# A change to a kernel

A Trainium2 kernel in raw Bass. Each change is traced through the code before it is run; then its result is given, and at the end why.

## The inputs

From the reference program:

~~~python
kernel_name = 'mk_gps_d1_gnn_r8_9b27e5'
~~~

The reference program's inputs, by name, type and shape:

~~~text
x: float32 [12500, 256]
src: int32 [200000]
dst: int32 [200000]
edge_type_8: int32 [200000]
edge_weight: float32 [200000]
L0_gnn_weight: float32 [8, 256, 256]
L0_gnn_root: float32 [256, 256]
L0_gnn_bias: float32 [256]
L0_mix_wq: float32 [256, 256]
L0_mix_bq: float32 [256]
L0_mix_wk: float32 [256, 256]
L0_mix_bk: float32 [256]
L0_mix_wv: float32 [256, 256]
L0_mix_bv: float32 [256]
L0_mix_wo: float32 [256, 256]
L0_mix_bo: float32 [256]
L0_ffn_router_w1: float32 [256, 128]
L0_ffn_router_b1: float32 [128]
L0_ffn_router_w2: float32 [128, 6]
L0_ffn_router_b2: float32 [6]
L0_ffn_expert_w1: float32 [6, 256, 256]
L0_ffn_expert_b1: float32 [6, 256]
L0_ffn_expert_w2: float32 [6, 256, 256]
L0_ffn_expert_b2: float32 [6, 256]
L0_ffn_expert_w3: float32 [6, 256, 256]
L0_ffn_expert_b3: float32 [6, 256]
~~~

## The kernel

This version passes the check below. Parts that the changes do not touch are left out, as marked.

~~~python
import concourse.bass as bass
from concourse import mybir
from concourse.alu_op_type import AluOpType as ALU
from contextlib import ExitStack
F32 = mybir.dt.float32
F32R = mybir.dt.float32r
I32 = mybir.dt.int32
ACT = mybir.ActivationFunctionType
AX = mybir.AxisListType
N, C, E, REL = 12500, 256, 200000, 8
HEADS, EXPERTS = 8, 6
P = 128
KC = C // P
NT = P
SUB = 4
NS = SUB * NT
SUPER = -(-N // NS)
# ... lines 18 to 21 left out
BT = 4
BE = BT * P
# ... lines 24 to 36 stand in the diff
LN_EPS = 1e-5
DEN_EPS = 1e-6
def gps_layer(nc, x, src, dst, etype, ew, g_w, g_root, g_b, wq, bq, wk, bk, wv, bv, wo, bo,
              r_w1, r_b1, r_w2, r_b2, e_w1, e_b1, e_w2, e_b2, e_w3, e_b3, out):
    assert BLOCKS >= REAL_BLOCKS and E == ROWS * LIN and LAST_T == 2
# ... lines 42 to 48 stand in the diff
    with whole:
        def sbuf(scope, name, shape, dt=F32):
            return scope.enter_context(nc.sbuf_tensor(name, shape, dt))
        def psum(scope, name, shape=(P, 512)):
            return scope.enter_context(nc.psum_tensor(name, list(shape), F32))
        def sem(name):
            return whole.enter_context(nc.semaphore(name))
        ident = sbuf(whole, "ident", [P, P])
        head_mask = sbuf(whole, "head_mask", [P, P])
        iota_w = sbuf(whole, "iota_w", [P, P])
        eps_ln = sbuf(whole, "eps_ln", [P, 1])
# ... lines 60 to 71 stand in the diff
        with pa:
# ... lines 73 to 107 left out
            lin_w = sbuf(pa, "lin_w", [P, LIN])
            lin_df = lin_d[:, :].bitcast(F32)[0:ROWS, :]
            lin_tf = lin_t[:, :].bitcast(F32)[0:ROWS, :]
# ... lines 111 to 129 stand in the diff
            edge_r = sbuf(pa, "edge_r", [REL, 4, P])
            lnk = sbuf(pa, "lnk", [REL, 5, P + 1])
            worst = sbuf(pa, "worst", [P, 3])
# ... lines 133 to 143 left out
            proj_done, z_done, e_done, kf_done, kv_acc, kv_zero = (
                sem(n) for n in ("proj_done", "z_done", "e_done", "kf_done", "kv_acc", "kv_zero"))
            y_mm, y_ev, w_hi_set, w_split = (sem(n) for n in ("y_mm", "y_ev", "w_hi_set", "w_split"))
            wkv_in, wr_in, small_in, bkv_in, rows_in_e, lin_in = (
# ... lines 148 to 164 stand in the diff
                def load(s):
# ... lines 166 to 172 left out
                def store_xt(s):
                    sp.wait_ge(lo_set, KC * (s + 1))
                    sp.dma_start(xt_tab[s, :, :], xhl[:, s % 2, :, :, :].bitcast(F32).rearrange("p h k n -> p (h k n)")
# ... lines 176 to 191 stand in the diff
                for u in range(TILES_N):
# ... lines 193 to 198 left out
                    if u == 67:
                        sp.wait_ge(seg_set, 1)
# ... lines 201 to 215 stand in the diff
                                 yst[0:rows, u % 2, :, :].rearrange("p r c -> p (r c)")).then_inc(y_out[u % 2], 16)
# ... lines 217 to 222 stand in the diff
                    act.dma_start(wr_raw[:, k, :, :], g_w[:, k * P:(k + 1) * P, :].rearrange("r p n -> p r n")
# ... lines 224 to 246 left out
                def high(s):
                    act.wait_ge(tr_done, s + 1)
                    if s >= 2:
                        act.wait_ge(xt_out[s % 2], 16 * (s // 2))
                    W = tiles_of(s) * NT
                    for k in range(KC):
                        act.activation(xhl[:, s % 2, 0, k, 0:W], tb[k][:, 0:W], ACT.Copy).then_inc(hi_set, 1)
# ... lines 254 to 293 left out
            def _(pool):
# ... lines 295 to 307 left out
                pool.iota(send[:, :], pattern=[[0, 1]], base=NT, channel_multiplier=NT,
# ... lines 309 to 314 stand in the diff
                disorder = pool.value_load(flag_row[0:1, 0:1], min_val=0, max_val=1 << 24)
# ... lines 316 to 325 left out
            def _(dve):
# ... lines 327 to 363 left out
                def by_tile(n, dest, c):
                    nb = P if c < 3 else LAST
                    turned(n, dest[:, c * BE:c * BE + nb * BT].rearrange("p (b q) -> p q b", q=BT),
                           misc[:, :].rearrange("p (q b) -> p q b", q=BT)[:, :, 0:nb])
# ... lines 368 to 372 left out
                def tiles_of_nodes(part):
# ... lines 374 to 391 left out
                    if part == 3:
                        dve.tensor_scalar(some[:, :], lohi[:, 1:2], 1.0, None, ALU.min)
# ... lines 394 to 406 stand in the diff
                        dve.drain()
# ... lines 408 to 459 left out
                def count_all_pairs():
                    disorder = dve.value_load(flag_row[0:1, 0:1], min_val=0, max_val=1 << 24)
                    with dve.If(disorder > 0):
# ... lines 463 to 466 left out
                        with dve.Fori(0, ROWS):
# ... lines 468 to 478 left out
                            dve.sem_inc(brute_used, 1)
                def edges(u):
                    if u == 1:
                        dve.wait_ge(misc_full, M_BIAS + 1)
# ... lines 483 to 498 stand in the diff
                            dve.tensor_reduce(vmm[:, i, :, :].rearrange("p c q -> p (c q)"), by_q, AX.X, op)
                        dve.drain()
# ... lines 501 to 515 stand in the diff
                        dve.memset(same[:, LIN:LIN + 1], 0.0)
                        dve.tensor_tensor(same[0:ROWS, 1:LIN], lin_df[:, 1:LIN], lin_df[:, 0:LIN - 1], ALU.is_equal)
                    if u == 8:
# ... lines 519 to 536 stand in the diff
                        for i, col in ((0, 0), (1, LIN - 1)):
# ... lines 538 to 546 left out
                    if 21 <= u < 25:
                        dve.drain()
# ... lines 549 to 555 stand in the diff
                                          AX.X, ALU.max)
                        dve.tensor_copy(more_row[:, :], misc[0:1, P:P + TROWS]).then_inc(misc_free, 1)
# ... lines 558 to 572 left out
                    if u == 56 + 2 * REL:
# ... lines 574 to 580 stand in the diff
                    if 75 <= u < 79:
# ... lines 582 to 592 stand in the diff
                scales(0)
                dve.wait_ge(w_hi_set, 1)
                dve.tensor_tensor(wkv_lo[:, :, :], wkv_raw, wkv_hi[:, :, :].bitcast(F32), ALU.subtract).then_inc(w_split, 1)
# ... lines 596 to 628 left out
            def _(pe):
# ... lines 630 to 642 left out
                def kv_sum(u):
                    n = NT if u < TILES_N - 1 else LAST_ROWS
                    pe.wait_ge(kf_done, u + 1)
                    for k in range(KC):
# ... lines 647 to 666 stand in the diff
                        pe.wait_ge(vmm_done, n + 1)
                        pe.wait_ge(misc_free, M_VMM + n)
                        for q in range(BT):
# ... lines 670 to 681 stand in the diff
                        pe.wait_ge(misc_free, M_ENDS)
# ... lines 683 to 690 left out
                    if u == 54:
                        pe.wait_ge(fills_done, 1)
                        pe.wait_ge(misc_free, M_FILL)
                        for i in range(2):
# ... lines 695 to 704 stand in the diff
# ... lines 705 to 732 left out
        pc = ExitStack()
        with pc:
# ... lines 735 to 776 left out
            with ExitStack() as px:
                ring = sbuf(px, "ring", [P, SLOTS, PT, C])
# ... lines 779 to 795 stand in the diff
# ... lines 796 to 802 left out
            def sums(t):
                return acc[:, t * C:(t + 1) * C]
# ... lines 805 to 837 left out
            LOOP = layout(loop_items, 0, {"act": 0, "dve": 0})
# ... lines 839 to 848 left out
            y_ready, y_stored, xc_in, x1_in = (sem(n) for n in ("y_ready", "y_stored", "xc_in", "x1_in"))
            ft_hi_set, h_lo_set = (sem(n) for n in ("ft_hi_set", "h_lo_set"))
            w_in = [sem(f"w{i}_in") for i in range(3)]
# ... lines 852 to 862 stand in the diff
                return (i + 1) * M + plan[kind, arg][1]
            def done(i, plan, kind, arg):
                _, _, eng, c = plan[kind, arg]
# ... lines 866 to 882 stand in the diff
# ... lines 883 to 893 left out
                def load_w(i, w, into):
# ... lines 895 to 901 stand in the diff
# ... lines 902 to 909 left out
# ... lines 910 to 915 stand in the diff
                    load_x1(s + 1)
                    store(s)
                sp.wait_ge(*done(SUPER - 2, LOOP, "w3", (0, 1)))
# ... lines 919 to 925 left out
                sp.wait_ge(y_stored, 16 * (SUPER + 2))
# ... lines 927 to 971 stand in the diff
# ... lines 972 to 976 left out
                def queries(i, plan):
                    for m in range(KC):
                        b = take(i, plan, "q", m)
                        act.activation(eq[:, m, :], b[:, 0:NS], ACT.Exp, bias=bias_t[:, BQ + m:BQ + m + 1])
# ... lines 981 to 993 stand in the diff
                    T = tiles(plan)
                    W = T * NT
                    more = plan is LOOP
# ... lines 997 to 1020 left out
                    for e in range(EXPERTS):
# ... lines 1022 to 1031 left out
                        if e == 1:
                            gone(act.activation(gate_t[:, 0:W], take(i, plan, "gt", 0)[0:8, 0:W], ACT.Copy))
# ... lines 1034 to 1041 stand in the diff
                act.dma_start(rw2_sb[:, :], r_w2).then_inc(small_c, 16)
# ... lines 1043 to 1063 left out
            def _(dve):
# ... lines 1065 to 1084 left out
                def denominators(i, plan):
# ... lines 1086 to 1091 left out
                    dve.tensor_copy(rden_c[:, :, :].rearrange("p t (h d) -> p (t h) d", h=HEADS),
                                    rden[:, :, :].rearrange("p t h -> p (t h)").unsqueeze(2)
                                    .to_broadcast([P, SUB * HEADS, C // HEADS])).then_inc(rden_ready, 1)
                def attention(i, plan):
                    for k in range(KC):
# ... lines 1097 to 1136 stand in the diff
                    dve.reg_add(xpasses, xpasses, 16)
# ... lines 1138 to 1193 left out
                def iteration(i, plan):
# ... lines 1195 to 1239 left out
                    for e in range(EXPERTS):
# ... lines 1241 to 1250 left out
                        if more and e == 2:
# ... lines 1252 to 1258 stand in the diff
                            dve.drain()
# ... lines 1260 to 1267 left out
                        if e == 1:
                            dve.drain()
                            for h in range(T // 2):
                                b = take(i, plan, "b3", h)
                                gone(dve.tensor_tensor(y[:, 2 * h:2 * h + 2, :],
                                                       b[:, :].rearrange("p (t c) -> p t c", t=2),
                                                       y[:, 2 * h:2 * h + 2, :], ALU.add))
# ... lines 1275 to 1281 stand in the diff
                            dve.sem_inc(y_ready, 1)
# ... lines 1283 to 1302 left out
            def _(pe):
# ... lines 1304 to 1355 left out
                def turn(i, plan):
                    for k in range(KC):
# ... lines 1358 to 1360 left out
                            last = pe.transpose(b[:, t * NT:(t + 1) * NT], xn[:, t, k * P:(k + 1) * P], ident[:, :])
# ... lines 1362 to 1373 stand in the diff
                    into = acc[:, bass.ds(t * C, C)]
                    pe.matmul(into, xsel[:, :], xhi[:, :], start=False, stop=False, skip_group_check=True)
                    pe.matmul(into, xsel[:, :], xlo[:, :], start=False, stop=False, skip_group_check=True
                              ).then_inc(xrows_used, 1)
# ... lines 1378 to 1505 left out
~~~

## The check

Each version is built for the chip and then run in the instruction-level simulator with its race detector on. The run must end, and the outputs must be finite and agree with the reference within bounds. A version can fail by a data race, a semaphore race, a deadlock, NaN or inf, wrong values, a read of memory that it has not written, or a refusal by the build. The simulator fills memory that was never written with NaN and refuses most reads of bytes that still belong to an earlier tile.

## Change 1, to the kernel above

~~~diff
--- before.py
+++ after.py
@@ -24,13 +24,16 @@
 REAL_BLOCKS = -(-E // BE)
 BLOCKS = 400
 TILES = BLOCKS * BT
-TROWS = SUB * (SUPER + 1)
+TROWS = SUB * SUPER
 ROWS, LIN = 125, 1600
 PART = LIN // 4
-RANGE = 18
-PT = 6
-PARTS = SUB * RANGE // PT
-SLOTS = 3
+RANGE = 17
+SIZES = (6, 6, 5)
+PT = max(SIZES)
+PARTS = SUB * len(SIZES)
+SLOTS, BUFS = 4, 3
+PAD = (RANGE + 1) * P
+NOWHERE = 1.0e9
 AHEAD_W3 = {0: 3, 1: 4, 2: 5, 3: 7, 4: 9, 5: 11}
 BESIDE_W3 = {2: 6, 3: 8, 4: 10}
 YB = 4
@@ -42,7 +45,8 @@
     y_tab = nc.dram_tensor("y_tab", [N * REL, C], F32).ap()
     xt_tab = nc.dram_tensor("xt_tab", [SUPER, P, 2 * KC * NS], F32).ap()
     seg_tab = nc.dram_tensor("seg_tab", [E], F32).ap()
-    coef_tab = nc.dram_tensor("coef_tab", [E], F32).ap()
+    etab = nc.dram_tensor("etab", [E + PAD, 3], F32).ap()
+    dpad = nc.dram_tensor("dpad", [-(-E // P), P], I32).ap()
     def tiles_of(s):
         return SUB if s < SUPER - 1 else LAST_T
     whole = ExitStack()
@@ -60,12 +64,9 @@
         BQ, RB1, EB1, EB2, NB = 0, 2, 3, 15, 27
         bias_t = sbuf(whole, "bias_t", [P, 32])
         out_bias = sbuf(whole, "out_bias", [P, C])
-        dst_t = sbuf(whole, "dst_t", [P, TILES])
-        coef_t = sbuf(whole, "coef_t", [P, TILES])
-        idx_t = sbuf(whole, "idx_t", [P, TILES], I32)
         lo_row = sbuf(whole, "lo_row", [1, TROWS], I32)
         more_row = sbuf(whole, "more_row", [1, TROWS], I32)
-        any_row = sbuf(whole, "any_row", [1, SUPER + 1], I32)
+        any_row = sbuf(whole, "any_row", [1, SUPER], I32)
         kv_bd = sbuf(whole, "kv_bd", [P, KC, P])
         ksum_h = sbuf(whole, "ksum_h", [P, KC, HEADS // KC])
         pa = ExitStack()
@@ -111,19 +112,28 @@
             is_r = lin_df
             same = sbuf(pa, "same", [P, LIN + 1])
             seg = sbuf(pa, "seg", [P, LIN])
-            crow = sbuf(pa, "crow", [P, BC, BE])
             vmm = sbuf(pa, "vmm", [P, 2, BC, BT])
             diag = sbuf(pa, "diag", [P, 2, BT, P])
             vmax_b = rows_f[:, 0, :, :].rearrange("p c k -> p (c k)")[:, 0:TILES]
             vmin_b = rows_f[:, 1, :, :].rearrange("p c k -> p (c k)")[:, 0:TILES]
             over = rows_f[:, 2, :, :].rearrange("p c k -> p (c k)")[:, 0:TILES]
-            cand = crow[:, :, :].rearrange("p c k -> p (c k)")[:, 0:TILES]
             bid = sbuf(pa, "bid", [P, TILES])
             sstart = sbuf(pa, "sstart", [P, 1])
             send = sbuf(pa, "send", [P, 1])
             lohi = sbuf(pa, "lohi", [P, 2])
             some = sbuf(pa, "some", [P, 1])
-            any_f = sbuf(pa, "any_f", [1, SUPER + 1])
+            any_f = sbuf(pa, "any_f", [1, SUPER])
+            tile_i = sbuf(pa, "tile_i", [P, 2], I32)
+            two_i = sbuf(pa, "two_i", [P, 2, P], I32)
+            two_f = sbuf(pa, "two_f", [P, 2, P])
+            inside = sbuf(pa, "inside", [P, 2, P])
+            place = sbuf(pa, "place", [P, 2, P])
+            near = sbuf(pa, "near", [P, 2])
+            pad3 = sbuf(pa, "pad3", [P, RANGE + 1, 3])
+            lin_s = sbuf(pa, "lin_s", [P, LIN], I32)
+            lin3 = sbuf(pa, "lin3", [P, LIN, 3])
+            lin3_i = lin3[:, :, :].bitcast(I32)
+            cand = lin_s[:, :].bitcast(F32)[:, 0:TILES]
             ends = sbuf(pa, "ends", [P, 4, REL])
             cols8 = sbuf(pa, "cols8", [P, 2, REL])
             fb_in8 = sbuf(pa, "fb_in8", [P, 2, REL])
@@ -148,17 +158,18 @@
                 sem(n) for n in ("wkv_in", "wr_in", "small_in", "bkv_in", "rows_in_e", "lin_in"))
             pads_set, ident_set, consts_set, misc_full, misc_free = (
                 sem(n) for n in ("pads_set", "ident_set", "consts_set", "misc_full", "misc_free"))
-            rows_done, vmm_done, row_ready, ends_done, worst_done, fills_done, seg_set, seg_out, acc_done = (
-                sem(n) for n in ("rows_done", "vmm_done", "row_ready", "ends_done", "worst_done", "fills_done",
+            vmm_done, row_ready, ends_done, worst_done, fills_done, seg_set, seg_out, acc_done = (
+                sem(n) for n in ("vmm_done", "row_ready", "ends_done", "worst_done", "fills_done",
                                  "seg_set", "seg_out", "acc_done"))
-            flag_set, brute_used, brute_in, coef_set, coef_out, crow_in, crow_free = (
-                sem(n) for n in ("flag_set", "brute_used", "brute_in", "coef_set", "coef_out", "crow_in", "crow_free"))
+            flag_set, brute_used, brute_in, coef_set, etab_out = (
+                sem(n) for n in ("flag_set", "brute_used", "brute_in", "coef_set", "etab_out"))
+            dpad_out, tile_set, two_in, pad3_set = (sem(n) for n in ("dpad_out", "tile_set", "two_in", "pad3_set"))
             flat_n = 3 * P * BE
             def by_block(a):
                 return a[0:flat_n].rearrange("(c p k) -> p c k", p=P, k=BE)
             def by_row(a):
                 return a.rearrange("(p k) -> p k", k=LIN)
-            M_BIAS, M_DST, M_IDX, M_VMM, M_ROW, M_ENDS, M_WORST, M_FILL, M_COEF = 0, 1, 5, 9, 17, 18, 19, 20, 21
+            M_BIAS, M_VMM, M_ROW, M_ENDS, M_WORST, M_FILL = 0, 1, 9, 10, 11, 12
             block = pa.enter_context(nc.Block())
             @block.sync
             def _(sp):
@@ -176,16 +187,24 @@
                                  ).then_inc(xt_out[s % 2], 16)
                 load(0)
                 sp.wait_ge(pads_set, 1)
-                for i, a in enumerate((dst, etype, src)):
-                    sp.dma_start(rows_i[:, i, 0:3, :], by_block(a)).then_inc(rows_in_e, 16)
-                    sp.dma_start(rows_i[0:FULL, i, 3, :],
-                                 a[flat_n:flat_n + FULL * BE].rearrange("(p k) -> p k", k=BE)).then_inc(rows_in_e, 16)
-                    sp.dma_start(rows_i[FULL:FULL + 1, i, 3, 0:REST],
-                                 a[E - REST:E].rearrange("(p k) -> p k", p=1)).then_inc(rows_in_e, 16)
+                sp.dma_start(rows_i[:, 0, 0:3, :], by_block(dst)).then_inc(rows_in_e, 16)
+                sp.dma_start(rows_i[0:FULL, 0, 3, :],
+                             dst[flat_n:flat_n + FULL * BE].rearrange("(p k) -> p k", k=BE)).then_inc(rows_in_e, 16)
+                sp.dma_start(rows_i[FULL:FULL + 1, 0, 3, 0:REST],
+                             dst[E - REST:E].rearrange("(p k) -> p k", p=1)).then_inc(rows_in_e, 16)
                 sp.dma_start(rows_i[FULL:FULL + 1, 0, 3, REST:BE],
                              dst[E - (BE - REST):E].rearrange("(p k) -> p k", p=1)).then_inc(rows_in_e, 16)
-                for a, into in ((dst, lin_d), (etype, lin_t), (ew, lin_w)):
+                for a, into in ((dst, lin_d), (etype, lin_t), (ew, lin_w), (src, lin_s)):
                     sp.dma_start(into[0:ROWS, :], by_row(a)).then_inc(lin_in, 16)
+                whole_tiles = E // P
+                sp.dma_start(dpad[0:whole_tiles, :].rearrange("(a t) k -> a (t k)", a=2),
+                             dst[0:whole_tiles * P].rearrange("(a k) -> a k", a=2)).then_inc(dpad_out, 16)
+                for h in range(2):
+                    sp.dma_start(dpad[whole_tiles:whole_tiles + 1, h * (P // 2):(h + 1) * (P // 2)],
+                                 dst[E - P // 2:E].rearrange("(a k) -> a k", a=1)).then_inc(dpad_out, 16)
+                sp.wait_ge(pad3_set, 2)
+                sp.dma_start(etab[E:E + PAD, :].rearrange("(p k) c -> p (k c)", p=P),
+                             pad3[:, :, :].rearrange("p k c -> p (k c)")).then_inc(etab_out, 16)
                 sp.wait_ge(w_split, 1)
                 load(1)
                 store_xt(0)
@@ -201,15 +220,8 @@
                         sp.dma_start(by_row(seg_tab), seg[0:ROWS, :]).then_inc(seg_out, 16)
                     if u == 80:
                         sp.wait_ge(coef_set, 1)
-                        sp.dma_start(by_row(coef_tab), lin_w[0:ROWS, :]).then_inc(coef_out, 16)
-                    if u == 82:
-                        sp.wait_ge(coef_out, 16)
-                        sp.wait_ge(crow_free, 1)
-                        sp.dma_start(crow[:, 0:3, :], by_block(coef_tab)).then_inc(crow_in, 16)
-                        sp.dma_start(crow[0:FULL, 3, :],
-                                     coef_tab[flat_n:flat_n + FULL * BE].rearrange("(p k) -> p k", k=BE)).then_inc(crow_in, 16)
-                        sp.dma_start(crow[FULL:FULL + 1, 3, 0:REST],
-                                     coef_tab[E - REST:E].rearrange("(p k) -> p k", p=1)).then_inc(crow_in, 16)
+                        sp.dma_start(etab[0:E, :].rearrange("(p k) c -> p (k c)", k=LIN),
+                                     lin3[0:ROWS, :, :].rearrange("p k c -> p (k c)")).then_inc(etab_out, 16)
                     sp.wait_ge(y_ev, YB * (u + 1))
                     rows = NT if u < TILES_N - 1 else LAST_ROWS
                     sp.dma_start(y_tab.rearrange("(n r) c -> n (r c)", r=REL)[u * NT:u * NT + rows, :],
@@ -217,6 +229,7 @@
                 for i in range(2):
                     sp.wait_ge(y_out[i], 16 * ((TILES_N + 1 - i) // 2))
                     sp.wait_ge(xt_out[i], 16 * ((SUPER + 1 - i) // 2))
+                sp.wait_ge(etab_out, 32)
             @block.scalar
             def _(act):
                 for k in range(KC):
@@ -309,6 +322,15 @@
                           allow_small_or_imprecise_dtypes=True)
                 pool.iota(bid[:, :], pattern=[[1, TILES]], base=0, channel_multiplier=0,
                           allow_small_or_imprecise_dtypes=True).then_inc(consts_set, 1)
+                pool.memset(pad3[:, :, 0:1].bitcast(I32), 0)
+                pool.memset(pad3[:, :, 2:3], 0.0).then_inc(pad3_set, 1)
+                pool.memset(pad3[:, :, 1:2], NOWHERE).then_inc(pad3_set, 1)
+                pool.wait_ge(tile_set, 1)
+                pool.wait_ge(dpad_out, 48)
+                for i in range(2):
+                    pool.indirect_dma_start(out=two_i[:, i, :], out_offset=None, in_=dpad[:, :],
+                                            in_offset=bass.IndirectOffsetOnAxis(ap=tile_i[:, i:i + 1], axis=0)
+                                            ).then_inc(two_in, 16)
                 pool.wait_ge(flag_set, 1)
                 pool.wait_ge(acc_done, 1)
                 pool.wait_ge(seg_out, 16)
@@ -394,13 +416,42 @@
                         dve.tensor_scalar(lohi[:, 0:1], lohi[:, 0:1], 4000.0, None, ALU.add)
                         dve.drain()
                         dve.tensor_tensor(lohi[:, 0:1], lohi[:, 0:1], some[:, :], ALU.mult)
-                        dve.drain()
-                        dve.tensor_scalar(lohi[:, 0:1], lohi[:, 0:1], float(TILES - RANGE), None, ALU.min)
-                        dve.drain()
-                        dve.tensor_tensor(lohi[:, 1:2], lohi[:, 1:2], lohi[:, 0:1], ALU.subtract)
-                        dve.drain()
-                        dve.tensor_scalar(lohi[:, 1:2], lohi[:, 1:2], float(-RANGE), 0.0, ALU.add, ALU.max
-                                          ).then_inc(row_ready, 1)
+                        dve.tensor_scalar(lohi[:, 1:2], lohi[:, 1:2], -1.0, 0.0, ALU.add, ALU.max)
+                        dve.drain()
+                        dve.tensor_scalar(lohi[:, :], lohi[:, :], float(E // P), None, ALU.min)
+                        dve.drain()
+                        dve.tensor_copy(tile_i[:, :], lohi[:, :]).then_inc(tile_set, 1)
+                        dve.tensor_scalar(place[:, 0, :], iota_w[:, :], -1.0, float(P), ALU.mult, ALU.add)
+                        dve.tensor_scalar(place[:, 1, :], iota_w[:, :], 1.0, None, ALU.add)
+                def edges_of_nodes():
+                    dve.wait_ge(two_in, 32)
+                    dve.tensor_copy(two_f[:, :, :], two_i[:, :, :])
+                    dve.drain()
+                    dve.tensor_scalar(inside[:, :, :], two_f[:, :, :], sstart[:, 0:1], None, ALU.is_ge)
+                    dve.drain()
+                    dve.scalar_tensor_tensor(out=inside[:, :, :], in0=two_f[:, :, :], scalar=send[:, 0:1], in1=inside[:, :, :],
+                                             op0=ALU.is_lt, op1=ALU.mult)
+                    dve.drain()
+                    dve.tensor_tensor(inside[:, :, :], inside[:, :, :], place[:, :, :], ALU.mult)
+                    dve.tensor_scalar(lohi[:, 0:1], lohi[:, 0:1], float(P), float(P), ALU.mult, ALU.add)
+                    dve.tensor_scalar(lohi[:, 1:2], lohi[:, 1:2], float(P), None, ALU.mult)
+                    dve.drain()
+                    dve.tensor_reduce(near[:, :], inside[:, :, :], AX.X, ALU.max)
+                    dve.drain()
+                    dve.tensor_tensor(lohi[:, 0:1], lohi[:, 0:1], near[:, 0:1], ALU.subtract)
+                    dve.tensor_tensor(lohi[:, 1:2], lohi[:, 1:2], near[:, 1:2], ALU.add)
+                    dve.drain()
+                    dve.tensor_tensor(lohi[:, 1:2], lohi[:, 1:2], lohi[:, 0:1], ALU.subtract)
+                    dve.drain()
+                    dve.tensor_scalar(lohi[:, 1:2], lohi[:, 1:2], float(-RANGE * P), 0.0, ALU.add, ALU.max)
+                    dve.drain()
+                    dve.tensor_scalar(lohi[:, 1:2], lohi[:, 1:2], float(P - 1), 1.0 / P, ALU.add, ALU.mult)
+                    dve.drain()
+                    dve.tensor_scalar(lohi[:, 1:2], lohi[:, 1:2], -255.0 / 512.0, None, ALU.add)
+                    dve.drain()
+                    dve.tensor_scalar(lohi[:, 1:2], lohi[:, 1:2], 8388608.0, None, ALU.add)
+                    dve.drain()
+                    dve.tensor_scalar(lohi[:, 1:2], lohi[:, 1:2], -8388608.0, None, ALU.add).then_inc(row_ready, 1)
                 def scan(r, part):
                     if part == 0:
                         dve.tensor_scalar(is_r, lin_tf, float(r), None, ALU.is_equal)
@@ -483,16 +534,9 @@
                         dve.tensor_copy(bias_t[:, 0:NB], misc[:, 0:NB]).then_inc(misc_free, 1)
                         dve.drain()
                         dve.tensor_tensor(out_bias[:, :], bgo_sb[:, 0, :], bgo_sb[:, 1, :], ALU.add)
-                        dve.wait_ge(rows_in_e, 16 * 10)
+                        dve.wait_ge(rows_in_e, 16 * 4)
                         dve.tensor_copy(rows_f[:, 0, :, :], rows_i[:, 0, :, :])
-                        dve.tensor_copy(rows_f[:, 1, :, :], rows_i[:, 1, :, :])
-                        dve.drain()
-                    if u == 2:
-                        dve.scalar_tensor_tensor(out=rows_f[:, 2, :, :], in0=rows_i[:, 2, :, :], scalar=float(REL),
-                                                 in1=rows_f[:, 1, :, :], op0=ALU.mult, op1=ALU.add)
-                        dve.drain()
-                        dve.tensor_scalar(rows_f[:, 2, :, :], rows_f[:, 2, :, :], 0.0, None, ALU.max
-                                          ).then_inc(rows_done, 1)
+                        dve.drain()
                     if u == 3:
                         by_q = rows_f[:, 0, :, :].rearrange("p c (q k) -> p (c q) k", q=BT)
                         for i, op in ((0, ALU.min), (1, ALU.max)):
@@ -501,15 +545,18 @@
                     if u == 4:
                         for h in range(4):
                             dve.memset(head_mask[32 * h:32 * h + 32, 32 * h:32 * h + 32], 1.0)
-                    if 5 <= u < 13:
-                        c = (u - 5) % 4
-                        by_tile(u - 5 + M_DST, dst_t if u < 9 else idx_t, c)
                     if u == 5:
-                        dve.wait_ge(lin_in, 48)
+                        dve.wait_ge(lin_in, 64)
                         dve.tensor_copy(lin_df, lin_d[0:ROWS, :])
                         dve.drain()
+                        dve.tensor_copy(lin3[0:ROWS, :, 1], lin_df)
                     if u == 6:
                         dve.tensor_copy(lin_tf, lin_t[0:ROWS, :])
+                        dve.drain()
+                        dve.scalar_tensor_tensor(out=scan_b, in0=lin_s[0:ROWS, :], scalar=float(REL), in1=lin_tf,
+                                                 op0=ALU.mult, op1=ALU.add)
+                        dve.drain()
+                        dve.tensor_copy(lin3_i[0:ROWS, :, 0], scan_b)
                         dve.drain()
                     if u == 7:
                         dve.memset(same[:, 0:1], 0.0)
@@ -519,18 +566,18 @@
                         dve.scalar_tensor_tensor(out=seg[0:ROWS, :], in0=lin_df, scalar=float(REL), in1=lin_tf,
                                                  op0=ALU.mult, op1=ALU.add).then_inc(seg_set, 1)
                     if u == 9:
-                        dve.tensor_tensor(crow[0:ROWS, 0:3, :].rearrange("p c k -> p (c k)")[:, 0:LIN - 1 - 64],
+                        dve.tensor_tensor(cand[0:ROWS, 0:LIN - 1 - 64],
                                           lin_df[:, 0:LIN - 1 - 64], lin_df[:, 1:LIN - 64], ALU.is_gt)
                         dve.drain()
                         dve.tensor_reduce(worst[0:ROWS, 0:1],
-                                          crow[0:ROWS, 0:3, :].rearrange("p c k -> p (c k)")[:, 0:LIN - 1 - 64],
+                                          cand[0:ROWS, 0:LIN - 1 - 64],
                                           AX.X, ALU.max)
                         dve.drain()
                     if u == 10:
-                        dve.tensor_tensor(crow[0:ROWS, 0, 0:64], lin_df[:, LIN - 65:LIN - 1], lin_df[:, LIN - 64:LIN],
+                        dve.tensor_tensor(cand[0:ROWS, 0:64], lin_df[:, LIN - 65:LIN - 1], lin_df[:, LIN - 64:LIN],
                                           ALU.is_gt)
                         dve.drain()
-                        dve.tensor_reduce(worst[0:ROWS, 2:3], crow[0:ROWS, 0, 0:64], AX.X, ALU.max)
+                        dve.tensor_reduce(worst[0:ROWS, 2:3], cand[0:ROWS, 0:64], AX.X, ALU.max)
                         dve.drain()
                         dve.tensor_tensor(worst[0:ROWS, 0:1], worst[0:ROWS, 0:1], worst[0:ROWS, 2:3], ALU.add
                                           ).then_inc(worst_done, 1)
@@ -549,7 +596,9 @@
                         tiles_of_nodes(u - 21)
                     if 25 <= u < 25 + 3 * REL:
                         scan((u - 25) // 3, (u - 25) % 3)
-                    if u == 26:
+                    if u == 27:
+                        edges_of_nodes()
+                    if u == 30:
                         dve.wait_ge(misc_full, M_ROW + 1)
                         dve.tensor_copy(lo_row[:, :], misc[0:1, 0:TROWS])
                         dve.tensor_reduce(any_f[:, :], misc[0:1, P:P + TROWS].rearrange("p (s t) -> p s t", t=SUB),
@@ -574,7 +623,6 @@
                         dve.sem_inc(brute_used, 1)
                         dve.sem_inc(acc_done, 1)
                     if u == 74:
-                        dve.memset(crow[:, 3, :], 0.0).then_inc(crow_free, 1)
                         count_all_pairs()
                         dve.tensor_scalar(acc_e, acc_e, 1.0, None, ALU.max)
                         dve.drain()
@@ -582,11 +630,9 @@
                         part = slice((u - 75) * PART, (u - 74) * PART)
                         dve.reciprocal(scan_f[:, part], acc_e[:, part])
                         dve.drain()
-                        last = dve.tensor_tensor(lin_w[0:ROWS, part], lin_w[0:ROWS, part], scan_f[:, part], ALU.mult)
+                        last = dve.tensor_tensor(lin3[0:ROWS, part, 2], lin_w[0:ROWS, part], scan_f[:, part], ALU.mult)
                         if u == 78:
                             last.then_inc(coef_set, 1)
-                    if 87 <= u < 91:
-                        by_tile(u - 87 + M_COEF, coef_t, u - 87)
                 dve.memset(vx[:, :, :, :], 1.0)
                 dve.memset(zero[:, :], 0.0).then_inc(kv_zero, 1)
                 statistics(0)
@@ -647,20 +693,10 @@
                         last = pe.matmul(pkv[:, k * (P + 1):(k + 1) * (P + 1)], kf[0:n, u % 2, k * P:(k + 1) * P],
                                          vx[0:n, u % 2, k, :], start=False, stop=True, skip_group_check=True)
                     last.then_inc(kv_acc, 1)
-                def turn_rows(n, rows, c):
-                    nb = P if c < 3 else LAST
-                    pe.wait_ge(misc_free, n)
-                    for q in range(BT):
-                        last = pe.transpose(misc[:, q * P:q * P + nb], rows[0:nb, c, q * P:(q + 1) * P], ident[0:nb, 0:nb])
-                    last.then_inc(misc_full, 1)
                 def edges(u):
                     if u == 0:
                         pe.wait_ge(small_in, 16 * 4)
                         pe.transpose(misc[:, 0:NB], bias_rows[0:NB, :], ident[0:NB, 0:NB]).then_inc(misc_full, 1)
-                    if 4 <= u < 12:
-                        if u == 4:
-                            pe.wait_ge(rows_done, 1)
-                        turn_rows(u - 4 + M_DST, rows_f[:, 0 if u < 8 else 2, :, :], (u - 4) % 4)
                     if 12 <= u < 20:
                         n = u - 12
                         nb = P if n % BC < 3 else LAST
@@ -670,12 +706,12 @@
                             last = pe.matmul(misc[:, q * P:q * P + nb], ones[0:nb, :], diag[0:nb, n % 2, q, 0:nb],
                                              start=True, stop=True)
                         last.then_inc(misc_full, 1)
-                    if u == 25:
+                    if u == 29:
                         pe.wait_ge(row_ready, 1)
                         pe.wait_ge(misc_free, M_ROW)
                         for i in range(2):
-                            last = pe.matmul(misc[0:1, P * i:P * i + TROWS], lohi[0:TROWS, i:i + 1],
-                                             ident[0:TROWS, 0:TROWS], start=True, stop=True)
+                            last = pe.transpose(misc[0:1, P * i:P * i + TROWS], lohi[0:TROWS, i:i + 1],
+                                                ident[0:TROWS, 0:TROWS])
                         last.then_inc(misc_full, 1)
                     if u == 50:
                         pe.wait_ge(ends_done, 1)
@@ -695,10 +731,6 @@
                             last = pe.transpose(misc[0:ROWS, i * REL:(i + 1) * REL], edge_r[:, 2 + i, 0:ROWS],
                                                 ident[0:REL, 0:REL])
                         last.then_inc(misc_full, 1)
-                    if 86 <= u < 90:
-                        if u == 86:
-                            pe.wait_ge(crow_in, 48)
-                        turn_rows(u - 86 + M_COEF, crow[:, :, :], u - 86)
                 pe.wait_ge(kv_zero, 1)
                 pe.matmul(pkv[:, 0:2 * (P + 1)], zero[:, 0:P], zero[:, :], start=True, stop=True)
                 pe.wait_ge(ident_set, 2)
@@ -779,17 +811,17 @@
                 xring = sbuf(px, "xring", [P, C])
             row_lo = sbuf(pc, "row_lo", [P, SLOTS, PT, C], F32R)
             xlo = sbuf(pc, "xlo", [P, C], F32R)
-            row_hi = sbuf(pc, "row_hi", [P, 2, PT, C], F32R)
-            sel = sbuf(pc, "sel", [P, 2, PT, NT], F32R)
-            ring_i = sbuf(pc, "ring_i", [P, 2, SUB * RANGE], I32)
-            rel_w = sbuf(pc, "rel_w", [P, 2, SUB * RANGE])
-            coef_w = sbuf(pc, "coef_w", [P, 2, SUB * RANGE])
+            row_hi = sbuf(pc, "row_hi", [P, BUFS, PT, C], F32R)
+            sel = sbuf(pc, "sel", [P, BUFS, PT, NT], F32R)
+            tab = sbuf(pc, "tab", [P, 2, SUB, RANGE, 3])
+            tab_i = tab[:, :, :, :, :].bitcast(I32)
+            rel_w = sbuf(pc, "rel_w", [P, 2, SUB, RANGE])
             base_t = sbuf(pc, "base_t", [P, SUB])
-            xring_i = sbuf(pc, "xring_i", [P, 1], I32)
+            xtab = sbuf(pc, "xtab", [P, 3])
+            xtab_i = xtab[:, :].bitcast(I32)
             xhi = sbuf(pc, "xhi", [P, C], F32R)
             xsel = sbuf(pc, "xsel", [P, NT], F32R)
             xrel = sbuf(pc, "xrel", [P, 1])
-            xcoef = sbuf(pc, "xcoef", [P, 1])
             with ExitStack() as ps:
                 stage = [sbuf(ps, f"stage{i}", [P, EXPERTS, KC, C]) for i in range(2)]
             stage_r = ht[:, 0, 0:KC * P].rearrange("p (k n) -> p k n", k=KC)
@@ -852,11 +884,11 @@
             wqr_in, wqr_hi_set, wqr_split, kw_full, kw_set = (
                 sem(n) for n in ("wqr_in", "wqr_hi_set", "wqr_split", "kw_full", "kw_set"))
             w_hi_set, w_split_c, root_done, small_c = (sem(n) for n in ("ew_hi_set", "ew_split", "root_done", "small_c"))
-            tab_ready, idx_ready, hi_ready, lo_ready, portion_used = (
-                sem(n) for n in ("tab_ready", "idx_ready", "hi_ready", "lo_ready", "portion_used"))
+            hi_ready, lo_ready, portion_used = (sem(n) for n in ("hi_ready", "lo_ready", "portion_used"))
+            tab_in = [sem(f"tab_in{i}") for i in range(2)]
             rows_in = [sem(f"rows_in{g}") for g in range(SLOTS)]
-            xidx_ready, xrows_in, xrows_used, xrows_split = (
-                sem(n) for n in ("xidx_ready", "xrows_in", "xrows_used", "xrows_split"))
+            xtab_in, xrows_in, xrows_used, xrows_split = (
+                sem(n) for n in ("xtab_in", "xrows_in", "xrows_used", "xrows_split"))
             def tiles(plan):
                 return LAST_T if plan is LAST_ONE else SUB
             def full(i, plan, kind, arg):
@@ -866,17 +898,21 @@
                 return emptied[eng], (i + 1) * nth[eng] + c
             def portions_before(n, p):
                 return PARTS * n + p + SLOTS
+            def tiles_of_portion(p):
+                t, j = p // len(SIZES), p % len(SIZES)
+                return [(t, sum(SIZES[0:j]) + q) for q in range(SIZES[j])]
+            def gathers(n, p):
+                a_group, b_group = ([SIZES[i % len(SIZES)] for i in range(p % SLOTS, end, SLOTS)] for end in (PARTS, p + 1))
+                return n * sum(a_group) + sum(b_group)
             block = pc.enter_context(nc.Block())
             def leftovers(eng, n, body):
-                some = eng.value_load(any_row[0:1, n:n + 1], min_val=0, max_val=TILES - RANGE)
+                some = eng.value_load(any_row[0:1, n:n + 1], min_val=0, max_val=TILES)
                 with eng.If(some > 0):
                     with eng.Fori(0, SUB) as t:
                         place = eng.snap(SUB * n + t).with_bounds(min_val=0, max_val=TROWS - 1)
-                        lo = eng.value_load(lo_row[0:1, bass.ds(place, 1)], min_val=0, max_val=TILES - RANGE)
-                        more = eng.value_load(more_row[0:1, bass.ds(place, 1)], min_val=0, max_val=TILES - RANGE)
+                        more = eng.value_load(more_row[0:1, bass.ds(place, 1)], min_val=0, max_val=TILES)
                         with eng.Fori(0, more) as i:
-                            body(eng.snap(t).with_bounds(min_val=0, max_val=SUB - 1), n,
-                                 eng.snap(lo + RANGE + i).with_bounds(min_val=0, max_val=TILES - 1))
+                            body(eng.snap(t).with_bounds(min_val=0, max_val=SUB - 1), n, place, i)
             @block.sync
             def _(sp):
                 def load_xc(s):
@@ -895,7 +931,17 @@
                     for k in range(KC):
                         sp.dma_start(stage[into][:, :, k, :],
                                      w[:, k * P:(k + 1) * P, :].rearrange("e p n -> p e n")).then_inc(w_in[i], 16)
+                def load_table(n):
+                    if n >= 2:
+                        sp.wait_ge(portion_used, portions_before(n - 1, 0))
+                    for t in range(SUB):
+                        start = sp.value_load(lo_row[0:1, SUB * n + t:SUB * n + t + 1], min_val=0, max_val=E + P)
+                        sp.dma_start(tab[:, n % 2, t, :, :].rearrange("p k c -> p (k c)"),
+                                     etab[bass.ds(start, RANGE * P), :].rearrange("(p k) c -> p (k c)", k=RANGE)
+                                     ).then_inc(tab_in[n % 2], 16)
                 sp.sem_inc(y_stored, 16)
+                load_table(0)
+                load_table(1)
                 for i, w in enumerate((wq, g_root)):
                     sp.dma_start(stage_q[:, i, :, :], w.rearrange("(k p) n -> p k n", p=P)).then_inc(wqr_in, 16)
                 load_xc(0)
@@ -910,6 +956,7 @@
                 sp.wait_ge(w_split_c, 3)
                 load_x1(0)
                 for s in range(SUPER - 2):
+                    load_table(s + 2)
                     sp.wait_ge(items_full, full(s, LOOP, "ft", 0))
                     load_xc(s + 2)
                     sp.wait_ge(*done(s, LOOP, "w3", (0, 1)))
@@ -927,45 +974,36 @@
             @block.gpsimd
             def _(pool):
                 xuses = pool.alloc_register("leftover_uses")
-                xcopies = pool.alloc_register("leftover_idx_copies")
-                for r in (xuses, xcopies):
-                    pool.reg_mov(r, 1)
+                xarrivals = pool.alloc_register("leftover_tables")
+                pool.reg_mov(xuses, 1)
+                pool.reg_mov(xarrivals, 16)
                 def count(register):
                     return pool.snap(register, min_val=1, max_val=1 << 24)
                 def rows(out_ap, idx_ap, signal):
                     pool.indirect_dma_start(out=out_ap, out_offset=None, in_=y_tab[:, :],
                                             in_offset=bass.IndirectOffsetOnAxis(ap=idx_ap, axis=0)
                                             ).then_inc(signal, 16)
-                def leftover(t, n, tile):
+                def leftover(t, n, place, i):
                     used = count(xuses)
                     pool.wait_ge(xrows_used, used)
                     pool.reg_add(xuses, xuses, 1)
-                    pool.tensor_copy(xring_i[:, :], idx_t[:, bass.ds(tile, 1)]).then_inc(xidx_ready, 1)
-                    copied = count(xcopies)
-                    pool.wait_ge(xidx_ready, copied)
-                    pool.reg_add(xcopies, xcopies, 1)
-                    rows(xring[:, :], xring_i[:, :], xrows_in)
-                def indices(n):
-                    for t in range(SUB):
-                        lo = pool.value_load(lo_row[0:1, SUB * n + t:SUB * n + t + 1], min_val=0, max_val=TILES - RANGE)
-                        pool.tensor_copy(ring_i[:, n % 2, t * RANGE:(t + 1) * RANGE], idx_t[:, bass.ds(lo, RANGE)]
-                                         ).then_inc(idx_ready, 1)
+                    start = pool.value_load(lo_row[0:1, bass.ds(place, 1)], min_val=0, max_val=E + P)
+                    edge = pool.snap(start + RANGE * P + i * P).with_bounds(min_val=0, max_val=E + PAD - P)
+                    pool.dma_start(xtab[:, :], etab[bass.ds(edge, P), :]).then_inc(xtab_in, 16)
+                    arrived = count(xarrivals)
+                    pool.wait_ge(xtab_in, arrived)
+                    pool.reg_add(xarrivals, xarrivals, 16)
+                    rows(xring[:, :], xtab_i[:, 0:1], xrows_in)
                 def portion(n, p):
+                    if p == 0:
+                        pool.wait_ge(tab_in[n % 2], 16 * SUB * (n // 2 + 1))
                     pool.wait_ge(portion_used, portions_before(n, p) - SLOTS + 1)
-                    for q in range(PT):
-                        c = p * PT + q
-                        rows(ring[:, p % SLOTS, q, :], ring_i[:, n % 2, c:c + 1], rows_in[p % SLOTS])
-                indices(0)
+                    for q, (t, k) in enumerate(tiles_of_portion(p)):
+                        rows(ring[:, p % SLOTS, q, :], tab_i[:, n % 2, t, k, 0:1], rows_in[p % SLOTS])
                 for n in range(SUPER):
-                    pool.wait_ge(idx_ready, SUB * (n + 1))
                     for p in range(PARTS):
                         portion(n, p)
-                        if p == SLOTS:
-                            indices(n + 1)
                     leftovers(pool, n, leftover)
-                pool.wait_ge(idx_ready, SUB * (SUPER + 1))
-                for p in range(2):
-                    portion(SUPER, p)
             @block.scalar
             def _(act):
                 act.sem_inc(emptied["act"], nth["act"] - mixed["act"])
@@ -981,13 +1019,12 @@
                         gone(act.activation(rq[:, m, :], b[:, 0:NS], ACT.Relu, bias=bias_t[:, BQ + m:BQ + m + 1]))
                 def high(n, p, first=0, end=PT):
                     if first == 0:
-                        act.wait_ge(tab_ready, n + 1)
-                        act.wait_ge(rows_in[p % SLOTS], 16 * PT * ((PARTS // SLOTS) * n + p // SLOTS + 1))
-                        act.wait_ge(portion_used, portions_before(n, p) - 1)
-                    for q in range(first, end):
-                        c = p * PT + q
-                        last = act.activation(row_hi[:, p % 2, q, :], ring[:, p % SLOTS, q, :],
-                                              ACT.Copy, scale=coef_w[:, n % 2, c:c + 1])
+                        act.wait_ge(tab_in[n % 2], 16 * SUB * (n // 2 + 1))
+                        act.wait_ge(rows_in[p % SLOTS], 16 * gathers(n, p))
+                        act.wait_ge(portion_used, portions_before(n, p) - BUFS + 1)
+                    for q, (t, k) in list(enumerate(tiles_of_portion(p)))[first:end]:
+                        last = act.activation(row_hi[:, p % BUFS, q, :], ring[:, p % SLOTS, q, :],
+                                              ACT.Copy, scale=tab[:, n % 2, t, k, 2:3])
                     if end == PT:
                         last.then_inc(hi_ready, 1)
                 def iteration(i, plan):
@@ -1034,8 +1071,9 @@
                         if more and e + 1 < EXPERTS:
                             high(i + 1, AHEAD_W3[e + 1])
                     if more:
-                        for p in range(2):
-                            high(i + 2, p)
+                        if i + 2 < SUPER:
+                            for p in range(2):
+                                high(i + 2, p)
                 act.sem_inc(h_lo_set, 2)
                 act.dma_start(wo_sb[:, :, :], wo.rearrange("(k p) n -> p k n", p=P)).then_inc(small_c, 16)
                 act.dma_start(rb2_sb[:, :], r_b2.rearrange("(a n) -> a n", a=1).to_broadcast([P, EXPERTS])).then_inc(small_c, 16)
@@ -1097,40 +1135,36 @@
                         b = take(i, plan, "rd", k)
                         gone(dve.tensor_tensor(qf[:, k, :], qf[:, k, :], b[:, 0:NS], ALU.mult))
                 def tables(n):
+                    dve.wait_ge(tab_in[n % 2], 16 * SUB * (n // 2 + 1))
                     for t in range(SUB):
-                        lo = dve.value_load(lo_row[0:1, SUB * n + t:SUB * n + t + 1], min_val=0, max_val=TILES - RANGE)
-                        cols = slice(t * RANGE, (t + 1) * RANGE)
-                        dve.tensor_scalar(rel_w[:, n % 2, cols], dst_t[:, bass.ds(lo, RANGE)], float(n * NS + t * NT), None,
+                        dve.tensor_scalar(rel_w[:, n % 2, t, :], tab[:, n % 2, t, :, 1], float(n * NS + t * NT), None,
                                           ALU.subtract)
-                        last = dve.tensor_copy(coef_w[:, n % 2, cols], coef_t[:, bass.ds(lo, RANGE)])
-                    last.then_inc(tab_ready, 1)
                     dve.drain()
                 def one_hot(n, p):
-                    dve.wait_ge(portion_used, portions_before(n, p) - 1)
-                    dve.tensor_tensor(sel[:, p % 2, :, :], iota_w[:, :].unsqueeze(1).to_broadcast([P, PT, NT]),
-                                      rel_w[:, n % 2, p * PT:(p + 1) * PT].unsqueeze(2).to_broadcast([P, PT, NT]), ALU.is_equal)
+                    dve.wait_ge(portion_used, portions_before(n, p) - BUFS + 1)
+                    (t, k), size = tiles_of_portion(p)[0], len(tiles_of_portion(p))
+                    dve.tensor_tensor(sel[:, p % BUFS, 0:size, :], iota_w[:, :].unsqueeze(1).to_broadcast([P, size, NT]),
+                                      rel_w[:, n % 2, t, k:k + size].unsqueeze(2).to_broadcast([P, size, NT]), ALU.is_equal)
                 def low_rows(n, p):
                     dve.wait_ge(hi_ready, PARTS * n + p + 1)
-                    for q in range(PT):
-                        c = p * PT + q
+                    for q, (t, k) in enumerate(tiles_of_portion(p)):
                         last = dve.scalar_tensor_tensor(out=row_lo[:, p % SLOTS, q, :], in0=ring[:, p % SLOTS, q, :],
-                                                        scalar=coef_w[:, n % 2, c:c + 1],
-                                                        in1=row_hi[:, p % 2, q, :].bitcast(F32),
+                                                        scalar=tab[:, n % 2, t, k, 2:3],
+                                                        in1=row_hi[:, p % BUFS, q, :].bitcast(F32),
                                                         op0=ALU.mult, op1=ALU.subtract)
                     last.then_inc(lo_ready, 1)
                 def prepare(n, p):
                     one_hot(n, p)
                     low_rows(n, p)
-                def leftover(t, n, tile):
-                    dve.tensor_scalar(xrel[:, :], dst_t[:, bass.ds(tile, 1)], base_t[:, bass.ds(t, 1)], float(n * NS),
+                def leftover(t, n, place, i):
+                    dve.wait_ge(xrows_in, dve.snap(xpasses, min_val=16, max_val=1 << 24))
+                    dve.tensor_scalar(xrel[:, :], xtab[:, 1:2], base_t[:, bass.ds(t, 1)], float(n * NS),
                                       ALU.subtract, ALU.subtract)
-                    dve.tensor_copy(xcoef[:, :], coef_t[:, bass.ds(tile, 1)])
-                    dve.drain()
-                    dve.wait_ge(xrows_in, dve.snap(xpasses, min_val=16, max_val=1 << 24))
+                    dve.drain()
                     dve.tensor_scalar(xsel[:, :], iota_w[:, :], xrel[:, 0:1], None, ALU.is_equal)
-                    dve.tensor_scalar(xhi[:, :], xring[:, :], xcoef[:, 0:1], None, ALU.mult)
-                    dve.drain()
-                    dve.scalar_tensor_tensor(out=xlo[:, :], in0=xring[:, :], scalar=xcoef[:, 0:1],
+                    dve.tensor_scalar(xhi[:, :], xring[:, :], xtab[:, 2:3], None, ALU.mult)
+                    dve.drain()
+                    dve.scalar_tensor_tensor(out=xlo[:, :], in0=xring[:, :], scalar=xtab[:, 2:3],
                                              in1=xhi[:, :].bitcast(F32), op0=ALU.mult, op1=ALU.subtract
                                              ).then_inc(xrows_split, 1)
                     dve.drain()
@@ -1252,7 +1286,8 @@
                             attention(i, plan)
                         if more and e == EXPERTS - 1:
                             leftovers(dve, i + 1, leftover)
-                            prepare(i + 2, 0)
+                            if i + 2 < SUPER:
+                                prepare(i + 2, 0)
                         if e == 0:
                             dve.wait_ge(y_stored, 16 * (i + 1))
                         else:
@@ -1275,7 +1310,8 @@
                         if more and e + 1 < EXPERTS:
                             prepare(i + 1, AHEAD_W3[e + 1])
                         if more and e == EXPERTS - 3:
-                            tables(i + 2)
+                            if i + 2 < SUPER:
+                                tables(i + 2)
                             with_bias(i + 1)
                         if e == EXPERTS - 1:
                             dve.drain()
@@ -1362,12 +1398,12 @@
                         filled(last)
                 def aggregate(n, p):
                     pe.wait_ge(lo_ready, PARTS * n + p + 1)
-                    into = sums(p * PT // RANGE)
-                    for q in range(PT):
-                        for half in (row_hi[:, p % 2, q, :], row_lo[:, p % SLOTS, q, :]):
-                            last = pe.matmul(into, sel[:, p % 2, q, :], half, start=False, stop=False, skip_group_check=True)
+                    for q, (t, k) in enumerate(tiles_of_portion(p)):
+                        for half in (row_hi[:, p % BUFS, q, :], row_lo[:, p % SLOTS, q, :]):
+                            last = pe.matmul(sums(t), sel[:, p % BUFS, q, :], half, start=False, stop=False,
+                                             skip_group_check=True)
                     last.then_inc(portion_used, 1)
-                def leftover(t, n, tile):
+                def leftover(t, n, place, i):
                     split = pe.snap(xblocks, min_val=1, max_val=1 << 24)
                     pe.wait_ge(xrows_split, split)
                     pe.reg_add(xblocks, xblocks, 1)
~~~

### Trace

1. The diff in order.
   - Constants: TROWS 104→100, RANGE 18→17, SIZES (6,6,5), PT=6, PARTS=12, SLOTS 3→4, BUFS=3, PAD=18*128=2304.
   - DRAM: `coef_tab` becomes `etab` [E+2304,3] and `dpad` [1563,128].
   - Whole scope: `dst_t`, `coef_t`, `idx_t` go.
   - Phase A buffers: `crow` goes; `lin_s`, `lin3`, `pad3`, `two_*`, `place` and others arrive; `cand` moves onto `lin_s`.
   - Phase A semaphores and the M_ numbers are renumbered.
   - SP, Pool, DVE and PE phase A: loads, padding, exact start edges, `lo_row` at u=29/30, row transposes removed.
   - Phase C: `tab` by DMA on SP, gathers by its column 0, three buffers for `row_hi`/`sel`, portions of 6, 6, 5, new leftovers, the lookahead past SUPER removed.

2. Input counts. `rows_in_e` gets four DMAs and the wait is `16 * 4`; `lin_in` gets four and the wait is 64. `dpad` is 1+2 DMAs, and Pool waits 48. E//P=1562, 1562*128=199936, and row 1562 gets the last 64 destinations twice, so all 1563 rows are written. `pad3_set` reaches 2 after the last memset; the unsignalled first memset precedes them, and each Pool core takes its share in order. `etab_out` is 16+16 and SP waits 32 before phase A ends.

3. Does `etab` hold the right data? Column 1 comes from `lin_df` at u=5, before `is_r` reuses those bytes at u=25. Column 0 is `scan_b` = 8*src+etype, at most 99999, exact in fp32 and copied as int32. Column 2 is written at u=75..78, the last with `coef_set`, and SP waits for that. The definition of `scan_b` is in left-out lines; u=6 precedes its scan use, and row 0 of `rows_f` was already reduced at u=3. Rows E..E+PAD get index 0, destination 1e9, coefficient 0.

4. `cand` over `lin_s`: `lin_s` is last read at u=6, followed by a drain, and `cand` is first written at u=9. LIN=TILES=1600, so the view fits.

5. `misc` numbering. Bias takes 0, the eight range rows 1..8, M_ROW=9, ends 10, worst 11, fill 12. PE at u=12..19 waits `M_VMM + n`, then at u=29 waits 9, which is bias plus eight evacuations. DVE at u=30 waits `M_ROW + 1`=10. Counts agree.

6. Can the new wait at u=27 hang? DVE signals `tile_set` at u=24; Pool then needs `dpad_out`, issued by SP early, and increments `two_in` to 32. PE needs `row_ready` only at u=29 and DVE needs PE's result at u=30. Pool's later waits (`flag_set`, `acc_done`, `seg_out`) come from later DVE and SP work. No cycle.

7. Start arithmetic. `place[:,0]` is 128−j and its maximum over inside edges is 128−first; start=128*lo+128−near is the first edge. `place[:,1]` gives last+1. With none inside in the tile, start moves one tile on and end stops at the tile's beginning, so nothing is lost. Tile 1562's duplicates can only raise the end by 64. An empty node tile that no edge tile overlaps has lo=0, start 128, length negative, clamped to 0. Ceiling: for x=0, 127/128−255/512=0.494 rounds to 0; for x=1, 1−0.498 rounds to 1; for x=128, 1.992−0.498=1.494 rounds to 1. Correct. The dependent operations have drains between them.
   `lo_row` values reach 200064 and go through `pe.transpose` with `ident[0:100,0:100]`, not a product of rounded numbers. `any_f` reshapes 100 as 25×4.

8. Bounds. Declared start ≤ E+P=200128; +17*128=202304=E+PAD, exactly the table's end. A leftover that `more` counts begins below the computed end, at most 200064, inside E+PAD−P=202176.

9. Table slots. `load_table(n)` for n≥2 waits `portions_before(n-1,0)`, taking the offset SLOTS as the initial count: all portions of n−2 are aggregated. Their gathers, Act scales, DVE low rows and `tables` all precede that. At s=0, `load_table(2)` needs super 0; at s=22, table 24 needs super 22. `tab_in[0]` is 64, 128, ... and every wait for 64 precedes the aggregation that lets the next load start, so no mixed count. Four DMAs share the semaphore, but the full total is awaited, as the Trainium skill's DMA page requires.

10. Portion counts. Slot 0 has p=0,4,8 with sizes 6,6,5=17; slot 1 has p=1,5,9 with 6,5,6=17; `gathers(1,4)`=17+12=29. Gather g requires g−3 portions used, matching four slots; `high` and `one_hot` require g−2, matching three buffers. 12 divides by 4 and 3, so slots continue over n. In a five-tile portion index 5 is never written, but `aggregate` enumerates only five. Act's slice with `end == PT` still signals.

11. Is `row_lo` still in step with `ring`? `ring` and `xring` leave their stack before `row_lo` and `xlo`, which have the same shapes, so an in-place overlay is likely. DVE reads ring[p%4,q] and writes row_lo[p%4,q]: same index, same dtype size, SLOTS changed in both. Act's read is ordered by `hi_ready`; PE's by `lo_ready`; Pool's next write by `portion_used`. Closed.

12. Lookahead end. At i=23, i+2=25 is not less than 25: Act skips `high`, DVE skips `prepare` and `tables`, Pool no longer gathers SUPER, and `load_table` ends at 24. At i=22 all handle 24. PE's aggregate calls are left out; nothing printed asks for super 25.

13. Leftovers. Pool waits `xrows_used`, loads `xtab`, waits its own arrival (16, 32, ...), then gathers by column 0. DVE now waits `xrows_in` before reading `xtab`, and drains before `xrel` and `xhi` are used. PE's inc frees both for the next pass.

14. Space. Phase C, with the overlay: ring +6144, `row_hi` +6144, `sel` +3072, tables about +500, tables removed −19200: smaller. Phase A: +29928 −8192 −19236 = about +2500 bytes; the total cannot be formed. Operands: indirect DMA on Pool with int32 [P,1] indices, a stride-3 DVE read, and a pointer scale in SBUF on Act are legal. `dpad` rows of 99968 elements divide by 128, so pieces exist.

15. Forecast. No fault was met. The riskiest access is reloading `tab[n%2]` while super n−2 might be read, closed by `sp.wait_ge(portion_used, portions_before(n - 1, 0))`. What remains is space in phase A and the left-out lines. A pass is expected.

Verdict before the run: it passes the check (chance of passing: 77 in 100).

### Result

The version passed the check.

## Why change 1 passed

A near version failed with a semaphore race:

~~~text
SemaphoreRace: Pool (I-9335) waits for semaphore $184 tab_in >= 64, which can be met by SP (I-7733) (incremented it to 16), SP (I-7747) (incremented it to 32), SP (I-7761) (incremented it to 48), SP (I-7775) (incremented it to 64) and also by SP (I-7747) (incremented it to 32), SP (I-7761) (incremented it to 48), SP (I-7775) (incremented it to 64), SP (I-7789) (incremented it to 80): on hardware the wait may pass after either.
~~~

From that version to this one:

~~~diff
--- before.py
+++ after.py
@@ -885,6 +885,6 @@
                 sem(n) for n in ("wqr_in", "wqr_hi_set", "wqr_split", "kw_full", "kw_set"))
             w_hi_set, w_split_c, root_done, small_c = (sem(n) for n in ("ew_hi_set", "ew_split", "root_done", "small_c"))
-            tab_in, hi_ready, lo_ready, portion_used = (
-                sem(n) for n in ("tab_in", "hi_ready", "lo_ready", "portion_used"))
+            hi_ready, lo_ready, portion_used = (sem(n) for n in ("hi_ready", "lo_ready", "portion_used"))
+            tab_in = [sem(f"tab_in{i}") for i in range(2)]
             rows_in = [sem(f"rows_in{g}") for g in range(SLOTS)]
             xtab_in, xrows_in, xrows_used, xrows_split = (
@@ -939,5 +939,5 @@
                         sp.dma_start(tab[:, n % 2, t, :, :].rearrange("p k c -> p (k c)"),
                                      etab[bass.ds(start, RANGE * P), :].rearrange("(p k) c -> p (k c)", k=RANGE)
-                                     ).then_inc(tab_in, 16)
+                                     ).then_inc(tab_in[n % 2], 16)
                 sp.sem_inc(y_stored, 16)
                 load_table(0)
@@ -997,5 +997,5 @@
                 def portion(n, p):
                     if p == 0:
-                        pool.wait_ge(tab_in, 16 * SUB * (n + 1))
+                        pool.wait_ge(tab_in[n % 2], 16 * SUB * (n // 2 + 1))
                     pool.wait_ge(portion_used, portions_before(n, p) - SLOTS + 1)
                     for q, (t, k) in enumerate(tiles_of_portion(p)):
@@ -1020,5 +1020,5 @@
                 def high(n, p, first=0, end=PT):
                     if first == 0:
-                        act.wait_ge(tab_in, 16 * SUB * (n + 1))
+                        act.wait_ge(tab_in[n % 2], 16 * SUB * (n // 2 + 1))
                         act.wait_ge(rows_in[p % SLOTS], 16 * gathers(n, p))
                         act.wait_ge(portion_used, portions_before(n, p) - BUFS + 1)
@@ -1136,5 +1136,5 @@
                         gone(dve.tensor_tensor(qf[:, k, :], qf[:, k, :], b[:, 0:NS], ALU.mult))
                 def tables(n):
-                    dve.wait_ge(tab_in, 16 * SUB * (n + 1))
+                    dve.wait_ge(tab_in[n % 2], 16 * SUB * (n // 2 + 1))
                     for t in range(SUB):
                         dve.tensor_scalar(rel_w[:, n % 2, t, :], tab[:, n % 2, t, :, 1], float(n * NS + t * NT), None,
~~~

The easiest place to break is the double-buffered `tab`: tables 0 and 1 are both requested at the start, by `load_table(0)` and `load_table(1)`, four DMAs each, and nothing makes table 1 wait for table 0. The near version counted both on one `tab_in`. Its message shows Pool's wait for 64 being met either by I-7733, I-7747, I-7761 and I-7775, or by the last three plus I-7789, likely table 1's first DMA. The wait could pass while one part of table 0 was still missing. The rule comes from the message. The Trainium skill's DMA page agrees: DMAs in flight together need one semaphore per in-flight slot, because order of issue is not order of completion.

This version increments `tab_in[n % 2]` and waits for `16 * SUB * (n // 2 + 1)`, so 64 on `tab_in[0]` needs all four DMAs of table 0.

Table 2 reuses that semaphore, but `sp.wait_ge(portion_used, portions_before(n - 1, 0))` holds it until super 0's twelve portions are aggregated. Those follow the gathers, scales and low rows, and so the waits for 64. Count and buffer are therefore both protected.

On a chip. No chip run of this version is shown, and a pass in the simulator leaves that open.

The trace in hindsight. The forecast was right. Step 9 decided it: it took `tab_in` per parity, ran the waits at 64, and used the `portion_used` wait to exclude a mixed count and an early overwrite. It did not spell out that tables 0 and 1 are in flight together, which the near run shows. The result settles the open space doubt of step 14 as far as the build and simulator go; it does not show whether `ring` and `row_lo` share bytes, which step 11 guessed. Steps 3 and 12 leaned on left-out lines: `scan_b`'s definition and PE's `aggregate` calls. The starting count of `portion_used` in steps 9 and 10 was inferred from `portions_before`.

To carry over. When a table becomes a double-buffered DMA load, check that each buffer in flight has its own semaphore, or that the wait takes the total of all DMAs in flight on it, and that the next load into that buffer is ordered after every read of the buffer, and after every wait on the earlier count or after the increments that those waits counted.
